# A change to a kernel

A Trainium2 kernel in raw Bass. Each change is traced through the code before it is run; then its result is given, and at the end why.

## The inputs

The reference program's inputs, by name, type and shape:

~~~text
L0_attn_x: float32 [2, 1024, 128]
L0_attn_Wq: float32 [128, 128]
L0_attn_bq: float32 [128]
L0_attn_Wk: float32 [128, 128]
L0_attn_bk: float32 [128]
L0_attn_Wv: float32 [128, 128]
L0_attn_bv: float32 [128]
L0_attn_Wa: float32 [16, 128]
L0_attn_ba: float32 [16]
L0_attn_Wb: float32 [16, 128]
L0_attn_bb: float32 [16]
L0_attn_conv_q: float32 [128, 1, 4]
L0_attn_conv_k: float32 [128, 1, 4]
L0_attn_conv_v: float32 [128, 1, 4]
L0_attn_Wo: float32 [128, 128]
L0_attn_bo: float32 [128]
L0_ffn_w_gate: float32 [352, 128]
L0_ffn_w_up: float32 [352, 128]
L0_ffn_w_down: float32 [128, 352]
L1_attn_Wqkv: float32 [128, 384]
L1_attn_bqkv: float32 [384]
L1_attn_Wproj: float32 [128, 128]
L1_attn_bproj: float32 [128]
L1_ffn_gate_w: float32 [128, 8]
L1_ffn_sh_gate: float32 [128, 256]
L1_ffn_sh_up: float32 [128, 256]
L1_ffn_sh_down: float32 [256, 128]
L1_ffn_rt_gate: float32 [8, 128, 256]
L1_ffn_rt_up: float32 [8, 128, 256]
L1_ffn_rt_down: float32 [8, 256, 128]
~~~

## The kernel

This version passes the check below. Parts that the changes do not touch are left out, as marked.

~~~python
import concourse.bass as bass
from concourse import mybir
from contextlib import ExitStack
F32 = mybir.dt.float32
BF16 = mybir.dt.bfloat16
I32 = mybir.dt.int32
ALU = mybir.AluOpType
ACT = mybir.ActivationFunctionType
AX = mybir.AxisListType
BATCH, SEQ, D = 2, 1024, 128
TOKENS = BATCH * SEQ
P = 128
TILES = TOKENS // P
# ... lines 14 to 21 left out
EXPERTS = 8
SLOTS = TILES + EXPERTS - 1
# ... lines 24 to 26 left out
class Chain:
    def __init__(self, eng, sem):
        self.eng, self.sem, self.n = eng, sem, 0
    def mark(self, instruction):
        instruction.then_inc(self.sem, 1)
        self.n += 1
        return self.n
    def link(self, instruction):
        self.mark(instruction)
        self.eng.wait_ge(self.sem, self.n)
class Kernel:
    def __init__(self, nc, ctx):
        self.nc, self.ctx, self.stage = nc, ctx, 0
# ... lines 40 to 52 left out
    def sb(self, name, shape, dt=F32, ctx=None):
        return (ctx or self.ctx).enter_context(self.nc.sbuf_tensor(name, shape, dt))
    def ps(self, name, shape, dt=F32, ctx=None):
# ... lines 56 to 71 left out
class Norm:
    def __init__(self, k, tag, ctx, xn=None):
# ... lines 74 to 84 left out
    def on_vector_stats(self, ch):
# ... lines 86 to 91 left out
        nc.vector.scalar_tensor_tensor(tmp[:, 4, :], tmp[:, 3, :], D / 4, tmp[:, 2, :], ALU.mult, ALU.add).then_inc(self.s_var, 1)
    def on_scalar(self, act):
        act.preload_act_table(ACT.Sqrt)
        act.wait_ge(self.s_var, 1)
        self.nc.scalar.activation(self.std[:, :], self.tmp[:, 4, :], ACT.Sqrt, bias=self.k.eps[:, 0:1], scale=1.0 / D).then_inc(self.s_std, 1)
# ... lines 97 to 99 left out
    def on_vector_apply(self, dve, at=0, count=TILES):
        dve.wait_ge(self.s_rstd, 1)
        for t in range(at, at + count):
            self.nc.vector.tensor_scalar(self.xn[:, t, :], self.k.x[:, t, :], self.mean[:, t:t + 1],
                                         self.rstd[:, t:t + 1], ALU.subtract, ALU.mult).then_inc(self.s_xn, 1)
class Quant:
    LINKS = 6
    SCALED = 4
    def __init__(self, k, tag, width, ctx, spare=None):
# ... lines 109 to 111 left out
        self.scale = k.sb(f"q_scale{tag}", [P, 2, self.nb], ctx=ctx)
# ... lines 113 to 121 left out
    def on_vector(self, ch, src, slot, s_y, halves=False):
        nc, xs, magic = self.nc, self.xs[:, :], self.magic[:, slot, :]
        ch.link(nc.vector.tensor_reduce(self.amax, self.blocks(src), AX.X, ALU.max, apply_absolute_value=True))
# ... lines 125 to 129 left out
        if not halves:
            nc.vector.scalar_tensor_tensor(self.y[:, slot, :], xs, ONE_BELOW, magic, ALU.mult, ALU.add).then_inc(s_y, 1)
            return
        at = [self.half(s) for s in range(2)]
        nc.vector.scalar_tensor_tensor(self.y[:, slot, at[0]], xs[:, at[0]], ONE_BELOW, magic[:, at[0]], ALU.mult, ALU.add).then_inc(s_y, 1)
        ch.link(nc.vector.scalar_tensor_tensor(self.y[:, slot, at[1]], xs[:, at[1]], ONE_BELOW, magic[:, at[1]], ALU.mult, ALU.add))
        ch.link(nc.vector.tensor_tensor(self.y[:, slot, at[1]], self.y[:, slot, at[1]], magic[:, at[1]], ALU.subtract))
    def on_gpsimd_round(self, slot, at=slice(None)):
# ... lines 138 to 144 left out
class Prepare:
# ... lines 146 to 164 left out
    def on_gpsimd(self, pool):
# ... lines 166 to 168 left out
        nc.gpsimd.affine_select(out=k.ident[:, :], in_=k.ident[:, :], compare_op=ALU.not_equal, fill=1.0,
                                base=0, pattern=[[-1, P]], channel_multiplier=1).then_inc(k.s_ident, 1)
# ... lines 171 to 176 left out
        nc, ch = self.nc, Chain(dve, self.s_dve)
# ... lines 178 to 202 left out
def fp4_ffn(k, tag, a, moe=None, delta=None, causal=None):
# ... lines 204 to 435 left out
HEADS = 16
DH = D // HEADS
TAPS = 4
CHUNK = 32
CHUNKS = SEQ // CHUNK
NC = BATCH * CHUNKS
PAIRS = CHUNK // 2
NORM_EPS = 1e-6
class Delta:
# ... lines 445 to 448 left out
        self.ones = k.sb("ones", [P, 1], ctx=ctx)
        self.pick = k.sb("pick", [P, DH, P], ctx=ctx)
        self.place = k.sb("place", [P, DH, P], ctx=ctx)
# ... lines 452 to 461 left out
    def on_sync(self, sp, w):
# ... lines 463 to 470 left out
        sp.dma_start(self.bo[:, :], w["bo"].to_broadcast([P, P])).then_inc(self.s_w, 16)
    def on_gpsimd(self, pool):
# ... lines 473 to 475 left out
        nc.gpsimd.memset(self.place[:, :, :], 0.0).then_inc(self.s_mask, 1)
        pool.wait_ge(self.s_mask, 2)
        heads = lambda t: t[:, :].rearrange("p (h d) -> p h d", d=DH)
        nc.gpsimd.affine_select(out=heads(self.same_head), in_=heads(self.same_head), compare_op=ALU.is_ge, fill=0.0, base=0,
                                pattern=[[-DH, HEADS], [0, DH]], channel_multiplier=1).then_inc(self.s_mask, 1)
        pool.wait_ge(self.s_mask, 3)
        nc.gpsimd.affine_select(out=heads(self.same_head), in_=heads(self.same_head), compare_op=ALU.is_ge, fill=0.0,
                                base=DH - 1, pattern=[[DH, HEADS], [0, DH]], channel_multiplier=-1).then_inc(self.s_mask, 1)
    def on_vector(self, dve):
        nc, k = self.nc, self.k
        dve.wait_ge(k.s_ident, 2)
        nc.vector.tensor_reduce(self.channel[:, :], k.ident[:, :].rearrange("p (h e) -> p e h", e=DH), AX.X,
                                ALU.add).then_inc(self.s_maskv, 1)
# ... lines 489 to 524 left out
def delta_front(k, delta, kT, decay, nab, bv, qpad, qdiag, xnT):
# ... lines 526 to 528 left out
    GROUP = BANK // P
# ... lines 530 to 535 left out
    with ExitStack() as ctx:
# ... lines 537 to 556 left out
        with nc.Block() as block:
            @block.gpsimd
            def _(pool):
# ... lines 560 to 565 left out
                for m in range(2):
                    nc.gpsimd.tensor_copy(gwide[:, m, :].rearrange("p (h d) -> p h d", d=DH),
                                          delta.gT[:, m, :].unsqueeze(2).to_broadcast([P, HEADS, DH])).then_inc(s_g, 1)
# ... lines 569 to 633 left out
            def _(act):
# ... lines 635 to 657 left out
                for j in range(TAPS):
                    nc.scalar.activation(diag[:, j, :], k.ident[:, :], ACT.Identity, scale=delta.taps[:, V, j:j + 1]).then_inc(s_diag, 1)
# ... lines 660 to 741 left out
def delta_scan(k, delta, hist, qT, kT, decay, nab, bv, s1, qpad, qdiag, xnT):
# ... lines 743 to 748 left out
    UNIT = BANK // 2
    with ExitStack() as ctx:
# ... lines 751 to 781 left out
        with nc.Block() as block:
            @block.gpsimd
            def _(pool):
# ... lines 785 to 790 left out
                def add_first(kind, p):
                    pool.wait_ge(s_dec[kind], p + 1)
                    pool.wait_ge(s_o1[kind], p + 1)
                    nc.gpsimd.tensor_tensor(decayed[:, kind], decayed[:, kind], outer1[:, kind], ALU.add).then_inc(s_added[kind], 1)
                nc.gpsimd.memset(start[:, OWN], 0.0).then_inc(s_init, 1)
                nc.gpsimd.tensor_copy(start[:, THROUGH], delta.channel[:, :].unsqueeze(2).to_broadcast([P, DH, NC])).then_inc(s_init, 1)
                def join_own(p):
                    pool.wait_ge(s_added[OWN], p + 1)
                    pool.wait_ge(s_o2[OWN], p + 1)
                    nc.gpsimd.tensor_tensor(hist[:, OWN, p], decayed[:, OWN], outer2_own[:, :, :], ALU.add).then_inc(s_state[OWN], 1)
# ... lines 801 to 840 left out
            def _(pe):
# ... lines 842 to 878 left out
                def query_sums(first, end):
                    pe.wait_ge(s_taken, 2 * NB)
                    pe.wait_ge(s_square, NSQ * end // TILES)
                    for t in range(first, end):
                        ins = nc.tensor.matmul(query[:, t:t + 1], squares[:, t * P:(t + 1) * P], delta.ones[:, :], start=True, stop=True)
# ... lines 884 to 892 left out
                for p in range(PAIRS):
# ... lines 894 to 902 left out
                    elif p + 1 < PAIRS:
                        for _ in range(3):
                            nc.tensor.matmul(query[:, P:], k.ident[:, :], k.ident[:, :].unsqueeze(1).to_broadcast([P, BANK // P - 1, P]),
# ... lines 906 to 912 left out
            def _(dve):
                def product(kind, p):
                    dve.wait_ge(s_key, p + 1)
                    wait(dve, s_state[kind], p)
                    state = before(kind, p).rearrange("p (a e) n -> p a (e n)", e=HALF).unsqueeze(2)
                    nc.vector.tensor_tensor(prod[:, kind].rearrange("p a t e n -> p a t (e n)"), state.to_broadcast([P, 2, 2, HALF * NC]),
                                            keys[:, p % 2].rearrange("p a t e n -> p a t (e n)"), ALU.mult).then_inc(s_prod[kind], 1)
                def weights(kind, p):
                    two = slice(2 * p, 2 * p + 2)
# ... lines 922 to 925 left out
                    if kind == OWN:
                        u = sums[:, kind, 2]
                        nc.vector.tensor_tensor(u, sums[:, kind, 1], bv[:, two, :], ALU.add).then_inc(s_ub, 1)
                        dve.wait_ge(s_ub, p + 1)
                    nc.vector.tensor_tensor(wt[:, kind, 0:2, :], u[:, 0, :].unsqueeze(1).to_broadcast([P, 2, NC]), ga[:, p],
                                            ALU.mult).then_inc(s_y[kind], 1)
                    dve.wait_ge(s_y[kind], p + 1)
                    nc.vector.tensor_tensor(wt[:, kind, 2, :], u[:, 1, :], wt[:, kind, 0, :], ALU.add).then_inc(s_w[kind], 1)
# ... lines 934 to 941 left out
                def join_through(p):
                    dve.wait_ge(s_o2[THROUGH], p + 1)
                    dve.wait_ge(s_added[THROUGH], p + 1)
                    nc.vector.tensor_tensor(hist[:, THROUGH, p], decayed[:, THROUGH], outer2[:, THROUGH], ALU.add).then_inc(s_state[THROUGH], 1)
# ... lines 946 to 951 left out
                for h in range(2):
                    at = slice(h * DH, (h + 1) * DH)
# ... lines 954 to 967 left out
                nc.vector.tensor_scalar(delta.q_norm[:, 1, :], delta.q_norm[:, 0, :], NORM_EPS, None, ALU.add).then_inc(s_qn, 1)
                dve.wait_ge(s_qn, 1)
                nc.vector.reciprocal(delta.q_scale[:, :], delta.q_norm[:, 1, :])
def delta_starts(k, delta, hist, first, qT, qa, decay, s1, qw, z, zT, za, zw, spare):
# ... lines 972 to 977 left out
    with ExitStack() as ctx:
        ends = spare[:, 0:2 * BATCH * CHUNKS * DH // NC, :].rearrange("p t n -> p (t n)").rearrange(
# ... lines 980 to 982 left out
        S = k.sb("S", [P, 2, BATCH, P], ctx=ctx)
# ... lines 984 to 989 left out
        with nc.Block() as block:
            @block.gpsimd
            def _(pool):
                def query_decays(piece):
                    at, steps = slice(piece * PIECE, (piece + 1) * PIECE), slice(2 * piece * PIECE, 2 * (piece + 1) * PIECE, 2)
# ... lines 995 to 997 left out
                for kind in range(2):
                    nc.gpsimd.tensor_copy(ends[:, :, kind].rearrange("p n b e -> p b n e"), by_chunk[:, kind]).then_inc(s_ends, 1)
# ... lines 1000 to 1039 left out
            def _(dve):
                def weigh_own(n):
# ... lines 1042 to 1046 left out
                    nc.vector.tensor_tensor(to, state, by.unsqueeze(1).to_broadcast([P, DH, NC]), ALU.mult)
                for c in range(CHUNKS - 1):
# ... lines 1049 to 1053 left out
                    nc.vector.tensor_tensor(R[:, (c + 1) % 2], psR[:, c % 2, 0:BATCH],
                                            delta.same_head[:, :].unsqueeze(1).to_broadcast([P, BATCH, P]), ALU.mult).then_inc(s_R, 1)
# ... lines 1056 to 1059 left out
            def _(act):
                def spread(c):
                    if c >= RING:
                        act.wait_ge(s_chain, c - RING + 1)
                    if c >= DIRECT:
                        act.wait_ge(s_ends, 2)
                        nc.scalar.copy(fin[:, c % RING].rearrange("p k b (h e) -> p (k b) h e", e=DH),
                                       ends[:, c].rearrange("p k b e -> p (k b) e").unsqueeze(2).to_broadcast([P, 2 * BATCH, HEADS, DH])
                                       ).then_inc(s_fin, 1)
                    else:
                        for kind in range(2):
                            nc.scalar.copy(fin[:, c % RING, kind].rearrange("p b (h e) -> p b h e", e=DH),
                                           by_chunk[:, kind, :, c, :].unsqueeze(2).to_broadcast([P, BATCH, HEADS, DH])).then_inc(s_fin, 1)
# ... lines 1073 to 1084 left out
def z_group(z, zT, c):
    at = slice(c * BANK // CHUNK, (c + 1) * BANK // CHUNK)
    return (zT[:, :, at].rearrange("p t n -> p n t"), z[:, c * BANK:(c + 1) * BANK].rearrange("p (n t) -> p n t", t=CHUNK))
def z_scaled(pool, k, zT, za, zw, decay, w1, c):
    at = slice(c * BANK // CHUNK, (c + 1) * BANK // CHUNK)
# ... lines 1090 to 1094 left out
def delta_out(k, delta, hist, first, z, kT, decay, w1, qw, zT, za, zw, oT, spare):
    nc = k.nc
    NB = TOKENS // BANK
# ... lines 1098 to 1103 left out
    with ExitStack() as ctx:
        ps = k.ps("out_ps", [P, NB, 2, PAIRS, PERB], ctx=ctx)
        through = k.sb("through", [P, 2, LAST, DH, PERB], ctx=ctx)
        extra = spare[:, 0:8, :].rearrange("p t n -> p (t n)").rearrange("p (a q n) -> p a q n", a=2, q=PAIRS)
# ... lines 1108 to 1111 left out
        def spread(ap, n):
            return ap.unsqueeze(2).to_broadcast([P, n, DH, PERB])
        def columns(c):
            return slice(c * PERB, (c + 1) * PERB)
        with nc.Block() as block:
# ... lines 1117 to 1123 left out
            def _(pe):
                def firsts(c, opens):
                    for e in range(DH):
                        nc.tensor.matmul(ps[:, c, 0], delta.place[:, e, :], first[:, :, e, columns(c)], start=opens and e == 0, stop=False)
                def seconds(kind, c, opens):
                    for e in range(DH):
                        nc.tensor.matmul(ps[:, c, 1], delta.place[:, e, :], hist[:, kind, :, e, columns(c)], start=opens and e == 0, stop=False)
# ... lines 1131 to 1167 left out
            def _(dve):
                for n, c in enumerate(ORDER):
# ... lines 1170 to 1177 left out
                    nc.vector.tensor_tensor(first[:, 1:, :, at], first[:, 1:, :, at], through[:, n % 2], ALU.add).then_inc(s_joined, 1)
                    nc.vector.tensor_tensor(late, late, spread(by_pair(zT[:, :, :])[:, :, 1, at], PAIRS), ALU.mult).then_inc(s_weighed, 1)
                    if n >= 1:
                        dve.wait_ge(s_weighed, n + 1)
                        nc.vector.tensor_tensor(hist[:, 0, :, :, at], hist[:, 0, :, :, at], late, ALU.add).then_inc(s_ready, 1)
# ... lines 1183 to 1186 left out
                    nc.vector.tensor_tensor(extra[:, n % 2, 0], extra[:, n % 2, 0], za[:, 0, at], ALU.add).then_inc(s_extra, 1)
                for n, c in enumerate(ORDER):
                    dve.wait_ge(s_y, n + 1)
                    for t in range(PER_TILE * c, PER_TILE * (c + 1)):
                        ins = nc.vector.scalar_tensor_tensor(k.x[:, t, :], z[:, t * P:(t + 1) * P], delta.q_scale[:, t:t + 1], k.x[:, t, :],
                                                             ALU.mult, ALU.add)
# ... lines 1193 to 1196 left out
            def _(act):
                for c in LATE_Z:
                    nc.scalar.copy(*z_group(z, zT, c)).then_inc(s_z, 1)
                for n, c in enumerate(ORDER):
                    act.wait_ge(s_o, n + 1)
                    to = oT[:, c * BANK:(c + 1) * BANK].rearrange("p (n q t) -> p t q n", t=2, q=PAIRS)
                    for t in range(2):
                        ins = nc.scalar.copy(to[:, t], ps[:, c, t])
# ... lines 1205 to 1210 stand in the diff
        self.shared_gu = k.sb("m_shared_gu", [P, 2, INNER], ctx=ctx)
        self.shared_down = k.sb("m_shared_down", [P, HALVES, D], ctx=ctx)
        self.gu = k.sb("m_gu", [P, EXPERTS, 2 * INNER], ctx=ctx)
        self.down = k.sb("m_down", [P, EXPERTS, HALVES * D], ctx=ctx)
        self.not_yet = k.sb("m_not_yet", [P, P], ctx=ctx)
# ... lines 1216 to 1225 stand in the diff
        self.s_w, self.s_c = k.sem("s_mw"), k.sem("s_mc")
        self.LOADS = 7
    def on_sync(self, k, sp, w):
        sp.dma_start(self.router[:, :], w["gate_w"]).then_inc(self.s_w, 16)
        sp.dma_start(self.shared_gu[:, 0, :], w["sh_gate"]).then_inc(self.s_w, 16)
        sp.dma_start(self.shared_gu[:, 1, :], w["sh_up"]).then_inc(self.s_w, 16)
        sp.dma_start(self.shared_down[:, :, :], w["sh_down"].rearrange("(t p) c -> p t c", p=P)).then_inc(self.s_w, 16)
        for m, name in enumerate(("rt_gate", "rt_up")):
            sp.dma_start(self.gu[:, :, m * INNER:(m + 1) * INNER], w[name].rearrange("e p i -> p e i")).then_inc(self.s_w, 16)
        sp.dma_start(self.down[:, :, :].rearrange("p e (t c) -> p e t c", c=D),
# ... lines 1236 to 1250 stand in the diff
    return dram.rearrange("(p t) c -> p t c", t=TILES)
def moe_ffn(k, moe, rows_dram, result_dram, tag, out=None):
    nc = k.nc
    NB = TOKENS // BANK
    GROUP = BANK // P
    ET = [P, EXPERTS, TILES]
    with ExitStack() as ctx:
        f = lambda name, shape, dt=F32: k.sb(f"{name}{tag}", shape, dt, ctx=ctx)
        ln = Norm(k, tag, ctx)
        xnT = f("xnT", [P, TOKENS])
        xs = f("xs", [P, TILES, D])
# ... lines 1262 to 1276 stand in the diff
        rowsT, silu, h, hT = f("rowsT", [P, 2, P]), f("r_silu", [P, 2, INNER]), f("r_h", [P, 2, INNER]), f("r_hT", [P, 2, INNER])
        back = f("back", [P, TILES, D])
        bank = k.ps(f"m_bank{tag}", [P, 8, BANK], ctx=ctx)
        shared_gu = bank[:, 0:4, :].rearrange("p (h m) c -> p h m c", m=2)
        shared_y = bank[:, 4:6, :]
        logits, counts, numbers = bank[:, 6, :], bank[:, 7, :], bank[:, 6, 0:2 * SLOTS]
        gu, tph, y, tpx = bank[:, 0:2, :], bank[:, 2:4, :], bank[:, 4:6, :], bank[:, 6:8, :]
        names = ("s_ndve", "s_ntp", "s_xnT", "s_lg", "s_top", "s_score", "s_hot", "s_cnt", "s_rdve", "s_xs", "s_kept", "s_slot", "s_number", "s_lane",
                 "s_found", "s_filled", "s_source", "s_target", "s_which", "s_sgu", "s_ssilu", "s_sh", "s_sy", "s_sres")
        (s_ndve, s_tp, s_xnT, s_lg, s_top, s_score, s_hot, s_cnt, s_dve, s_xs, s_kept, s_slot, s_number, s_lane, s_found, s_filled, s_source,
# ... lines 1287 to 1289 left out
        s_rows = [k.sem(f"s_rows{j}{tag}") for j in range(SLOTS)]
        s_back = [k.sem(f"s_back{n}{tag}") for n in range(4)]
        te = logits[:, 0:TILES * EXPERTS].rearrange("p (t e) -> p t e", e=EXPERTS)
        within, totals = (counts[:, n * BANK // 2:n * BANK // 2 + TILES * EXPERTS].rearrange("p (e t) -> p e t", t=TILES) for n in range(2))
        flat = lambda ap: ap.rearrange("p e t -> p (e t)")
        by_tile = lambda t: t[:, :, :].rearrange("p e t -> p t e")
        wide = lambda t, shape: t.unsqueeze(2).to_broadcast(shape)
        with nc.Block() as block:
            @block.sync
            def _(sp):
                for g in range(NB):
                    sp.wait_ge(s_xs, GROUP * (g + 1))
                    sp.dma_start(by_partition(rows_dram)[:, GROUP * g:GROUP * (g + 1), :], xs[:, GROUP * g:GROUP * (g + 1), :]).then_inc(s_kept, 16)
                sp.wait_ge(s_stored, 16 * SLOTS)
                for g in range(4):
                    sp.dma_start(back[:, 4 * g:4 * g + 4, :], by_partition(result_dram[0:TOKENS, :])[:, 4 * g:4 * g + 4, :]).then_inc(s_back[g], 16)
                if out is not None:
                    for g in range(4):
                        sp.wait_ge(s_added, g + 1)
                        sp.dma_start(out.rearrange("b (t p) c -> p (b t) c", p=P)[:, 4 * g:4 * g + 4, :], k.x[:, 4 * g:4 * g + 4, :]
                                     ).then_inc(s_out, 16)
# ... lines 1311 to 1319 stand in the diff
                    nc.gpsimd.indirect_dma_start(out=rows[:, j, :], out_offset=None, in_=rows_dram[:, :],
                                                 in_offset=bass.IndirectOffsetOnAxis(ap=source[:, j:j + 1], axis=0)).then_inc(s_rows[j], 16)
                pool.wait_ge(s_target, 1)
                for j in range(SLOTS):
                    pool.wait_ge(s_res, j + 1)
# ... lines 1325 to 1328 left out
            def _(pe):
                def turn(g):
                    for t in range(GROUP * g, GROUP * (g + 1)):
                        pe.wait_ge(ln.s_xn, t + 1)
                        ins = nc.tensor.transpose(shared_gu[:, g // 2, g % 2, (t % GROUP) * P:(t % GROUP + 1) * P], ln.xn[:, t, :], k.ident[:, :])
                    ins.then_inc(s_tp, 1)
                def route(g):
                    pe.wait_ge(s_xnT, g + 1)
                    for t in range(GROUP * g, GROUP * (g + 1)):
                        ins = nc.tensor.matmul(logits[:, t * EXPERTS:(t + 1) * EXPERTS], xnT[:, t * P:(t + 1) * P],
                                               moe.router[:, :], start=True, stop=True)
                    ins.then_inc(s_lg, 1)
                def count():
                    pe.wait_ge(s_hot, 1)
                    hot = flat(onehot[:, :, :])
                    for n, to in enumerate((moe.not_yet, moe.ones)):
                        ins = nc.tensor.matmul(counts[:, n * BANK // 2:n * BANK // 2 + TILES * EXPERTS], to[:, :], hot, start=True, stop=True)
                    ins.then_inc(s_cnt, 1)
# ... lines 1347 to 1354 stand in the diff
                    return nc.tensor.matmul(shared_gu[:, half, m, :], moe.shared_gu[:, m, half * P:(half + 1) * P],
                                            xnT[:, c * BANK:(c + 1) * BANK], start=True, stop=True)
                def shared_gate_up(c, half):
                    if c >= 1:
                        pe.wait_ge(s_sh, HALVES * (c - 1) + half + 1)
# ... lines 1360 to 1362 left out
                def shared_project(c):
# ... lines 1364 to 1366 left out
                    for t in range(GROUP):
                        for half in range(HALVES):
                            ins = nc.tensor.matmul(shared_y[:, c % 2, t * D:(t + 1) * D], shared_hT[:, half, t * P:(t + 1) * P],
                                                   moe.shared_down[:, half, :], start=(half == 0), stop=(half == HALVES - 1))
# ... lines 1371 to 1378 left out
                def gate_up(j):
# ... lines 1380 to 1384 left out
                    nc.tensor.matmul(gu[:, j % 2, :], rowsT[:, j % 2, :], moe.gu[:, bass.ds(owner[j], 1), :],
# ... lines 1386 to 1393 left out
                def down(j, e):
# ... lines 1395 to 1399 left out
                    for t in range(HALVES):
                        ins = nc.tensor.matmul(y[:, j % 2, 0:D], hT[:, j % 2, t * P:(t + 1) * P],
                                               moe.down[:, bass.ds(e, 1), t * D:(t + 1) * D], start=(t == 0), stop=(t == HALVES - 1))
                    ins.then_inc(s_y, 1)
                def expert_of(j):
                    return pe.value_load(which[0:1, j:j + 1], min_val=0, max_val=EXPERTS - 1)
# ... lines 1406 to 1408 left out
                pe.wait_ge(moe.s_w, moe.LOADS * 16)
# ... lines 1410 to 1433 left out
                for j in range(SLOTS):
                    if j + 1 < SLOTS:
                        gate_up(j + 1)
                    if j + 2 < SLOTS:
# ... lines 1438 to 1442 left out
                down(SLOTS - 1, owner.pop(SLOTS - 1))
                if out is None:
                    pe.wait_ge(s_stored, 16 * SLOTS)
                    keep_busy(k, gu[:, 0, :], 5)
            @block.scalar
            def _(act):
# ... lines 1449 to 1472 left out
                act.preload_act_table(ACT.Silu)
                shared_act(1)
                act.wait_ge(s_score, 1)
                for t in range(TILES):
# ... lines 1477 to 1483 stand in the diff
                columns(1)
                for j in range(SLOTS):
                    act.wait_ge(s_gu, j + 1)
                    if j >= 2:
                        act.wait_ge(s_h, j - 1)
                    nc.scalar.activation(silu[:, j % 2, :], gu[:, j % 2, 0:INNER], ACT.Silu).then_inc(s_silu, 1)
                    if j + 2 < SLOTS:
# ... lines 1491 to 1493 left out
            def _(dve):
# ... lines 1495 to 1501 left out
                def shared_residual(c):
                    dve.wait_ge(s_sy, c + 1)
                    xr = k.x[:, GROUP * c:GROUP * (c + 1), :].rearrange("p t c -> p (t c)")
                    nc.vector.scalar_tensor_tensor(xr, shared_y[:, c % 2, :], 0.5, xr, ALU.mult, ALU.add).then_inc(s_sres, 1)
                def chosen_expert():
                    dve.wait_ge(s_lg, NB)
                    nc.vector.tensor_reduce(top[:, :], te, AX.X, ALU.max).then_inc(s_top, 1)
                    dve.wait_ge(s_top, 1)
                    ch.link(nc.vector.tensor_tensor(eq[:, :, :], te, wide(top[:, :], [P, TILES, EXPERTS]), ALU.is_equal))
                    ch.link(nc.vector.tensor_tensor(ordered[:, :, :], eq[:, :, :],
                                                    moe.falling[:, :].unsqueeze(1).to_broadcast([P, TILES, EXPERTS]), ALU.mult))
                    ch.link(nc.vector.tensor_reduce(first[:, :], ordered[:, :, :], AX.X, ALU.max))
                    nc.vector.tensor_tensor(by_tile(onehot), ordered[:, :, :], wide(first[:, :], [P, TILES, EXPERTS]),
                                            ALU.is_equal).then_inc(s_hot, 1)
                def sorted_place():
# ... lines 1517 to 1542 stand in the diff
                    dve.wait_ge(s_filled, 1)
                    nc.vector.tensor_scalar(source[:, :], filled[:, :], -1.0, 0.0, ALU.add, ALU.max).then_inc(s_source, 1)
                def targets():
# ... lines 1546 to 1552 stand in the diff
                    nc.vector.tensor_copy(which[:, :], owner2[:, :]).then_inc(s_which, 1)
                def result(j):
                    dve.wait_ge(s_y, j + 1)
                    nc.vector.tensor_copy(results[:, j, :], y[:, j % 2, 0:D]).then_inc(s_res, 1)
                ln.on_vector_stats(Chain(dve, s_ndve))
# ... lines 1558 to 1573 left out
                for j in range(SLOTS):
# ... lines 1575 to 1580 left out
                result(SLOTS - 2)
                result(SLOTS - 1)
                for g in range(4):
                    dve.wait_ge(s_back[g], 16)
                    xr = k.x[:, 4 * g:4 * g + 4, :].rearrange("p t c -> p (t c)")
                    nc.vector.scalar_tensor_tensor(xr, back[:, 4 * g:4 * g + 4, :].rearrange("p t c -> p (t c)"), 0.5, xr,
                                                   ALU.mult, ALU.add).then_inc(s_added, 1)
# ... lines 1588 to 1591 left out
PARTS = 3
# ... lines 1593 to 1595 left out
ROWS = [[slot for first, end in ranges for slot in range(first, end)] for ranges in STORED]
# ... lines 1597 to 1600 left out
SCALE = float(DH) ** -0.5
# ... lines 1602 to 1625 left out
    at, out = 0, []
# ... lines 1627 to 1631 left out
def half_of(u, half):
    out = []
    for j, par, f, o, n in pieces_of(u)[1]:
        low, high = (0, BANK) if half is None else (half * BANK // 2, (half + 1) * BANK // 2)
        low, high = max(o, low), min(o + n, high)
        if low < high:
            out.append((j, par, f + (low - o) // P, low, high - low))
# ... lines 1639 to 1655 left out
def ring_table():
# ... lines 1657 to 1663 left out
    place = {x: n for n, x in enumerate(order)}
    return {x: (n % SLOTS_ST, order[n - SLOTS_ST] if n >= SLOTS_ST else None) for x, n in place.items()}
class CausalWeights:
    LOADS = 6
    def __init__(self, k, ctx):
# ... lines 1669 to 1671 left out
        self.wide = k.sb("c_wide", [P, 2, D], ctx=ctx)
        self.s_w = k.sem("s_cw")
    def on_sync(self, sp, w):
# ... lines 1675 to 1677 left out
        sp.dma_start(self.wide[:, 0, :], w["bqkv"][2 * D:].rearrange("(a n) -> a n", a=1).to_broadcast([P, D])).then_inc(self.s_w, 16)
        sp.dma_start(self.wide[:, 1, :], w["bproj"].rearrange("(a n) -> a n", a=1).to_broadcast([P, D])).then_inc(self.s_w, 16)
        sp.dma_start(self.proj[:, :], w["wproj"]).then_inc(self.s_w, 16)
def causal_attention(k, weights, parts_dram, tag="_c"):
    nc = k.nc
    NB = TOKENS // BANK
# ... lines 1684 to 1686 left out
    with ExitStack() as ctx:
# ... lines 1688 to 1690 left out
        wqkv, wp, bias, wide = weights.qkv, weights.proj, weights.bias, weights.wide
# ... lines 1692 to 1696 left out
        xnT = k.sb("xnT_c", [P, TOKENS], ctx=ctx)
# ... lines 1698 to 1704 left out
        ones = k.sb("c_ones", [PARTS, SEQ], BF16, ctx=ctx)
# ... lines 1706 to 1738 left out
        def first_head(eng, m, b):
            eng.wait_ge(s_lo, 4 * b + m + 3)
            o = HALFP * b
            for slot in ORDER[m]:
                eng.dma_start((QA, KA)[m][o:o + DH, 0, :], parts[0:P:HEADS, m, slot, b * SEQ:(b + 1) * SEQ]).then_inc(s_gat[0], 16)
                o += DH
        def gather(eng, g, m):
            h0, h1 = GROUPS[g]
            for b in range(BATCH):
                o, at = HALFP * b, slice(b * SEQ, (b + 1) * SEQ)
# ... lines 1749 to 1757 left out
        with nc.Block() as block:
            @block.sync
            def _(sp):
                sp.wait_ge(s_ones, 1)
                for b in range(BATCH):
                    o = HALFP * b + MAXROW
                    sp.dma_start(KA[o:o + PARTS, :, :], ones[:, :].unsqueeze(1).to_broadcast([PARTS, HEADS, SEQ])).then_inc(s_fill, 16)
# ... lines 1765 to 1788 left out
                rows = outs = ended = 0
                for u in range(-1, HEADS * NST + 1):
                    while rows < rows_due(u):
                        send_rows(rows)
                        while ended < outs:
                            send_out(ended, range(1, 4))
                            ended += 1
# ... lines 1796 to 1802 left out
                    while rows == HEADS and ended < outs:
                        send_out(ended, range(1, 4))
                        ended += 1
            @block.gpsimd
            def _(pool):
                nc.gpsimd.memset(ones[:, :], 1.0).then_inc(s_ones, 1)
# ... lines 1809 to 1817 left out
                nc.gpsimd.tensor_copy(sel[:, :, :, :], k.ident[:, :].rearrange("p (h s) -> p s h", s=DH).unsqueeze(3).to_broadcast(
                    [P, DH, HEADS, DH])).then_inc(s_set, 1)
                pool.wait_ge(s_set, 4)
                for n, base in enumerate((0, HALFP, -HALFP)):
                    nc.gpsimd.affine_select(out=shifted[:, n, :], in_=zb[:, :], compare_op=ALU.not_equal, fill=1.0, base=base,
                                            pattern=[[-1, P]], channel_multiplier=1).then_inc(s_set, 1)
                    nc.gpsimd.affine_select(out=shifted[:, 3 + n, :], in_=zb[:, :], compare_op=ALU.is_ge, fill=MASKED, base=base,
                                            pattern=[[-1, P]], channel_multiplier=1).then_inc(s_set, 1)
                pool.wait_ge(s_set, 10)
                for n, t in enumerate((idm, future)):
                    for half, s, shift in ((0, 0, 0), (0, 1, 1), (1, 0, 2), (1, 1, 0)):
                        at = slice(HALFP * half, HALFP * (half + 1))
# ... lines 1830 to 1834 left out
                def add_bias():
                    pool.wait_ge(s_w, 6 * 16)
                    pool.wait_ge(ln.s_xn, TILES)
                    nc.gpsimd.tensor_tensor(k.x[:, :, :], k.x[:, :, :], wide[:, 1, :].unsqueeze(1).to_broadcast([P, TILES, D]),
                                            ALU.add).then_inc(s_bias, 1)
                def split(h):
# ... lines 1841 to 1848 left out
                    nc.gpsimd.tensor_tensor(q[:, :, 0, :], nm, z, ALU.add).then_inc(s_split, 1)
                    pool.wait_ge(s_split, 4 * h + 2)
                    nc.gpsimd.tensor_tensor(lf, nm, q[:, :, 0, :], ALU.subtract).then_inc(s_split, 1)
                    pool.wait_ge(s_split, 4 * h + 3)
                    nc.gpsimd.tensor_tensor(q[:, :, 1, :], lf, z, ALU.add).then_inc(s_split, 1)
                    pool.wait_ge(s_split, 4 * h + 4)
                    nc.gpsimd.tensor_tensor(q[:, :, 2, :], lf, q[:, :, 1, :], ALU.subtract).then_inc(s_ms, 1)
                def causal(u):
                    _, pieces = pieces_of(u)
                    starts = [pieces[m][3] + P * (PLACE[pieces[m][0]] // 2 - pieces[m][2]) for m in MASKS[u % NST]]
                    if starts:
                        pool.wait_ge(s_pt, u + 1)
                        for n, at in enumerate(starts):
                            diag = PT[:, u % PRING, :, at:at + P]
                            ins = nc.gpsimd.affine_select(out=diag, in_=diag, compare_op=ALU.is_ge, fill=0.0, base=0,
                                                          pattern=[[0, BATCH], [1, P]], channel_multiplier=-1)
# ... lines 1865 to 1875 left out
            def _(dve):
# ... lines 1877 to 1879 left out
                def low(n):
                    dve.wait_ge(s_mid, n + 1)
                    hi, mid, lo = SLOT[n % 2]
                    nc.vector.tensor_tensor(part(n, lo), rest[:, n % RING, :], part(n, mid),
                                            ALU.subtract).then_inc(s_lo, 1)
                for n in range(NQK):
# ... lines 1886 to 1889 left out
                    nc.vector.scalar_tensor_tensor(rest[:, n % RING, :], bank[:, 4 + n % RING, :], bias[:, m:m + 1],
                                                   part(n, SLOT[m][0]), ALU.add, ALU.subtract).then_inc(s_rest, 1)
# ... lines 1892 to 1895 left out
                for g in range(4):
                    dve.wait_ge(s_v, g + 1)
                    b, j0 = g * 4 // QT, g * 4 % QT
                    nc.vector.tensor_tensor(V[:, b, j0:j0 + 4, :, 0:DH], bank[:, g, :].rearrange("p (j h d) -> p j h d", j=4, d=DH),
                                            wide[:, 0, :].rearrange("p (h d) -> p h d", d=DH).unsqueeze(1).to_broadcast([P, 4, HEADS, DH]),
                                            ALU.add).then_inc(s_vcopy, 1)
                dve.wait_ge(s_fresh, 1 + 2 * HALFQ)
                for m in range(HEADS * NMX):
# ... lines 1904 to 1907 left out
                    nc.vector.tensor_reduce(blockmax[:, h % 2, :, HALFQ * n:HALFQ * (n + 1)],
                                            slot_of((1, m)).rearrange("p b (n c) -> p b n c", c=P), AX.X, ALU.max, negate=True).then_inc(s_nm, 1)
# ... lines 1910 to 1929 left out
            def _(act):
# ... lines 1931 to 1936 left out
                for n in range(NQK):
# ... lines 1938 to 1941 left out
                    nc.scalar.activation(part(n, SLOT[m][0]), bank[:, 4 + r, :], ACT.Identity, bias=bias[:, m:m + 1]).then_inc(s_hi, 1)
# ... lines 1943 to 1957 left out
                for u in range(-1, HEADS * NST + 1):
                    if 0 <= u < HEADS * NST:
# ... lines 1960 to 1962 left out
                        nc.scalar.activation(PT[:, u % PRING, :, :], slot_of((0, u)), ACT.Exp, scale=SCALE).then_inc(s_pt, 1)
# ... lines 1964 to 1976 left out
            def _(pe):
# ... lines 1978 to 2008 left out
                def max_item(m):
# ... lines 2010 to 2015 left out
                    for n, end in zip(starts, starts[1:] + [HALFQ]):
                        i, spot = blocks[n]
# ... lines 2018 to 2101 left out
def build_program(nc, a, out):
    with ExitStack() as ctx:
# ... lines 2104 to 2112 left out
        moe = Moe(k, ctx)
# ... lines 2114 to 2149 left out
~~~

## The check

Each version is built for the chip and then run in the instruction-level simulator with its race detector on. The run must end, and the outputs must be finite and agree with the reference within bounds. A version can fail by a data race, a semaphore race, a deadlock, NaN or inf, wrong values, a read of memory that it has not written, or a refusal by the build. The simulator fills memory that was never written with NaN and refuses most reads of bytes that still belong to an earlier tile.

## Change 1, to the kernel above

~~~diff
--- before.py
+++ after.py
@@ -1205,6 +1205,9 @@
                     ins.then_inc(s_copied, 1)
 INNER = 256
 HALVES = INNER // P
+UNIT = 1.0 / P
+BELOW_HALF = 255.0 / 512.0
+TO_WHOLE = 1.5 * 2.0 ** 23
 class Moe:
     def __init__(self, k, ctx):
         self.router = k.sb("m_router", [P, EXPERTS], ctx=ctx)
@@ -1216,10 +1219,11 @@
         self.going = k.sb("m_going", [P, EXPERTS, TILES], ctx=ctx)
         self.ones = k.sb("m_ones", [P, P], ctx=ctx)
         self.falling = k.sb("m_falling", [P, EXPERTS], ctx=ctx)
-        self.full = k.sb("m_full", [P, TILES], ctx=ctx)
+        self.to_whole = k.sb("m_to_whole", [P, EXPERTS], ctx=ctx)
+        self.bounds = k.sb("m_bounds", [P, EXPERTS + 1], ctx=ctx)
         self.slot = k.sb("m_slot", [P, SLOTS], ctx=ctx)
-        self.edge = k.sb("m_edge", [P, SLOTS], ctx=ctx)
-        self.lane = k.sb("m_lane", [P, P], BF16, ctx=ctx)
+        self.slots = k.sb("m_slots", [P, SLOTS, TILES], BF16, ctx=ctx)
+        self.lanes = k.sb("m_lanes", [P, P, TILES], BF16, ctx=ctx)
         self.spare = k.sb("m_spare", [P, SLOTS], ctx=ctx)
         self.row = k.sb("m_row", [P, 1], ctx=ctx)
         self.ordinal = k.sb("m_ordinal", [P, TILES], BF16, ctx=ctx)
@@ -1236,15 +1240,22 @@
                      w["rt_down"].rearrange("e (t p) c -> p e t c", p=P)).then_inc(self.s_w, 16)
     def on_gpsimd(self, k, pool):
         nc = k.nc
-        nc.gpsimd.memset(self.ones[:, :], 1.0)
+        nc.gpsimd.memset(self.ones[:, :], UNIT)
+        nc.gpsimd.memset(self.to_whole[:, :], -TO_WHOLE)
+        nc.gpsimd.memset(self.bounds[:, :], 0.0)
         nc.gpsimd.memset(self.not_yet[:, :], 0.0).then_inc(self.s_c, 1)
         nc.gpsimd.memset(self.going[:, :, :], 1.0).then_inc(self.s_c, 1)
         pool.wait_ge(self.s_c, 2)
-        nc.gpsimd.affine_select(out=self.not_yet[:, :], in_=self.not_yet[:, :], compare_op=ALU.is_gt, fill=-1.0,
+        nc.gpsimd.affine_select(out=self.not_yet[:, :], in_=self.not_yet[:, :], compare_op=ALU.is_gt, fill=-UNIT,
                                 base=0, pattern=[[1, P]], channel_multiplier=-1)
         nc.gpsimd.memset(self.going[:, :, 0:1].rearrange("p e t -> p (e t)"), 0.0)
-        for t, base, step, by_partition in ((self.falling, EXPERTS, -1, 0), (self.full, 0, P, 0), (self.slot, 0, 1, 0), (self.edge, 0, P, 0),
-                                            (self.lane, 0, 1, 0), (self.spare, TOKENS + 1, P, 1), (self.row, 0, 1, TILES), (self.ordinal, 1, 1, 0)):
+        for t, base, step in ((self.slots, 0, 1), (self.lanes, -255, 4)):
+            ins = nc.gpsimd.iota(t[:, :, :], pattern=[[step, t.shape[1]], [0, TILES]], base=base, channel_multiplier=0,
+                                 allow_small_or_imprecise_dtypes=True)
+        ins.then_inc(self.s_c, 1)
+        pool.wait_ge(self.s_c, 3)
+        nc.gpsimd.tensor_scalar(self.lanes[:, :, :], self.lanes[:, :, :], 1.0 / 512.0, None, ALU.mult)
+        for t, base, step, by_partition in ((self.falling, EXPERTS, -1, 0), (self.slot, 0, 1, 0), (self.spare, TOKENS + 1, P, 1), (self.row, 0, 1, TILES), (self.ordinal, 1, 1, 0)):
             nc.gpsimd.iota(t[:, :], pattern=[[step, t.shape[1]]], base=base, channel_multiplier=by_partition,
                            allow_small_or_imprecise_dtypes=True)
 def by_partition(dram):
@@ -1262,15 +1273,15 @@
         shared_silu, shared_hT = f("sh_silu", [P, 2, BANK]), f("sh_hT", [P, 2, BANK])
         top, score, first, spot = (f(n, [P, TILES]) for n in ("top", "score", "first", "spot"))
         eq, ordered = f("eq", [P, TILES, EXPERTS]), f("ordered", [P, TILES, EXPERTS])
-        onehot, upto, rank, place, picked, more = (f(n, ET) for n in ("onehot", "upto", "rank", "place", "picked", "more"))
-        needed, ends, begins = (f(n, [P, EXPERTS]) for n in ("needed", "ends", "begins"))
+        onehot, upto, rank, place, picked = (f(n, ET) for n in ("onehot", "upto", "rank", "place", "picked"))
+        needed, ends, begins = f("needed", [P, EXPERTS]), moe.bounds[:, 1:], moe.bounds[:, 0:EXPERTS]
         ended = f("ended", [P, SLOTS, EXPERTS])
         owner, owner2 = f("owner", [P, SLOTS]), f("owner2", [P, SLOTS])
         which = f("which", [P, SLOTS], I32)
-        low, high, whole = f("low", [P, TILES]), f("high", [P, TILES]), f("whole", [P, TILES], I32)
-        in_slot = f("in_slot", [P, TILES, SLOTS])
-        number = f("number", [P, TILES, 2, SLOTS], BF16)
-        in_lane = f("in_lane", [P, TILES, P], BF16)
+        low, high = f("low", [P, TILES], BF16), f("high", [P, TILES], BF16)
+        in_slot = f("in_slot", [P, SLOTS, TILES], BF16)
+        number = f("number", [P, 2, SLOTS, TILES], BF16)
+        in_lane = f("in_lane", [P, P, TILES], BF16)
         filled, vacant = f("filled", [P, SLOTS]), f("vacant", [P, SLOTS])
         source, target = f("source", [P, SLOTS], I32), f("target", [P, SLOTS], I32)
         rows, results = f("rows", [P, SLOTS, D]), f("results", [P, SLOTS, D])
@@ -1311,9 +1322,6 @@
                     sp.wait_ge(s_out, 4 * 16)
             @block.gpsimd
             def _(pool):
-                pool.wait_ge(s_slot, 1)
-                nc.gpsimd.tensor_tensor(number[:, :, 1, :], in_slot[:, :, :], wide(moe.ordinal[:, :], [P, TILES, SLOTS]), ALU.mult
-                                        ).then_inc(s_number, 1)
                 pool.wait_ge(s_kept, 16 * NB)
                 pool.wait_ge(s_source, 1)
                 for j in range(SLOTS):
@@ -1347,8 +1355,8 @@
                 def token_numbers():
                     pe.wait_ge(s_number, 2)
                     for t in range(TILES):
-                        pe.wait_ge(s_lane, t // GROUP + 1)
-                        ins = nc.tensor.matmul(numbers, in_lane[:, t, :], number[:, t].rearrange("p a s -> p (a s)"),
+                        pe.wait_ge(s_lane, t // (TILES // 2) + 1)
+                        ins = nc.tensor.matmul(numbers, in_lane[:, :, t], number[:, :, :, t].rearrange("p a s -> p (a s)"),
                                                start=(t == 0), stop=(t == TILES - 1))
                     ins.then_inc(s_found, 1)
                 def shared_product(c, half, m):
@@ -1477,7 +1485,7 @@
                     nc.scalar.activation(xs[:, t, :], ln.xn[:, t, :], ACT.Identity, scale=score[:, t:t + 1]).then_inc(s_xs, 1)
                 shared_act(2)
                 act.wait_ge(s_slot, 1)
-                nc.scalar.activation(number[:, :, 0, :], in_slot[:, :, :], ACT.Identity, scale=moe.row[:, 0:1]).then_inc(s_number, 1)
+                nc.scalar.activation(number[:, 0], in_slot[:, :, :], ACT.Identity, scale=moe.row[:, 0:1]).then_inc(s_number, 1)
                 for n in range(HALVES + 1, NB * HALVES):
                     shared_act(n)
                 columns(0)
@@ -1517,26 +1525,24 @@
                     dve.wait_ge(s_cnt, 1)
                     dve.wait_ge(s_hot, 1)
                     ch.link(nc.vector.tensor_tensor_scan(flat(upto[:, :, :]), flat(moe.going[:, :, :]), flat(totals), 0.0, ALU.mult, ALU.add))
+                    ch.link(nc.vector.tensor_scalar(needed[:, :], upto[:, :, TILES - 1], BELOW_HALF, TO_WHOLE, ALU.add, ALU.add))
                     ch.mark(nc.vector.tensor_tensor(rank[:, :, :], upto[:, :, :], within, ALU.add))
-                    ch.link(nc.vector.tensor_tensor(more[:, :, :], wide(upto[:, :, TILES - 1], ET),
-                                                    moe.full[:, :].unsqueeze(1).to_broadcast(ET), ALU.is_gt))
-                    ch.link(nc.vector.tensor_reduce(needed[:, :], more[:, :, :], AX.X, ALU.add))
-                    ch.link(nc.vector.tensor_tensor_scan(ends[:, :], moe.ones[:, 0:EXPERTS], needed[:, :], 0.0, ALU.mult, ALU.add))
-                    ch.link(nc.vector.tensor_tensor(begins[:, :], ends[:, :], needed[:, :], ALU.subtract))
-                    ch.link(nc.vector.scalar_tensor_tensor(place[:, :, :], wide(begins[:, :], ET), float(P), rank[:, :, :], ALU.mult, ALU.add))
+                    ch.link(nc.vector.tensor_tensor_scan(ends, needed[:, :], moe.to_whole[:, :], 0.0, ALU.add, ALU.add))
+                    ch.link(nc.vector.scalar_tensor_tensor(place[:, :, :], wide(begins, ET), -BELOW_HALF, rank[:, :, :], ALU.add, ALU.add))
                     ch.link(nc.vector.tensor_tensor(picked[:, :, :], place[:, :, :], onehot[:, :, :], ALU.mult))
                     ch.link(nc.vector.tensor_reduce(spot[:, :], by_tile(picked), AX.X, ALU.add))
                 def slot_and_lane():
-                    ch.link(nc.vector.tensor_copy(whole[:, :], spot[:, :]))
-                    ch.link(nc.vector.tensor_scalar(whole[:, :], whole[:, :], -P, None, ALU.bitwise_and))
-                    ch.link(nc.vector.tensor_copy(high[:, :], whole[:, :]))
+                    ch.link(nc.vector.tensor_scalar(high[:, :], spot[:, :], TO_WHOLE, -TO_WHOLE, ALU.add, ALU.add))
+                    nc.vector.tensor_tensor(in_slot[:, :, :], moe.slots[:, :, :], high[:, :].unsqueeze(1).to_broadcast([P, SLOTS, TILES]),
+                                            ALU.is_equal).then_inc(s_slot, 1)
                     ch.link(nc.vector.tensor_tensor(low[:, :], spot[:, :], high[:, :], ALU.subtract))
-                    nc.vector.tensor_tensor(in_slot[:, :, :], wide(high[:, :], [P, TILES, SLOTS]),
-                                            moe.edge[:, :].unsqueeze(1).to_broadcast([P, TILES, SLOTS]), ALU.is_equal).then_inc(s_slot, 1)
-                    for t in range(TILES):
-                        ins = nc.vector.tensor_scalar(in_lane[:, t, :], moe.lane[:, :], low[:, t:t + 1], None, ALU.is_equal)
-                        if t % GROUP == GROUP - 1:
-                            ins.then_inc(s_lane, 1)
+                    dve.wait_ge(s_slot, 1)
+                    nc.vector.tensor_tensor(number[:, 1], in_slot[:, :, :], moe.ordinal[:, :].unsqueeze(1).to_broadcast([P, SLOTS, TILES]),
+                                            ALU.mult).then_inc(s_number, 1)
+                    for g in range(2):
+                        at = slice(g * TILES // 2, (g + 1) * TILES // 2)
+                        nc.vector.tensor_tensor(in_lane[:, :, at], moe.lanes[:, :, at], low[:, at].unsqueeze(1).to_broadcast(
+                            [P, P, TILES // 2]), ALU.is_equal).then_inc(s_lane, 1)
                 def sources():
                     dve.wait_ge(s_found, 1)
                     nc.vector.tensor_reduce(filled[:, :], numbers.rearrange("p (a s) -> p s a", a=2), AX.X, ALU.add).then_inc(s_filled, 1)
@@ -1546,7 +1552,7 @@
                     ch.link(nc.vector.scalar_tensor_tensor(vacant[:, :], filled[:, :], 0.0, moe.spare[:, :], ALU.is_equal, ALU.mult))
                     nc.vector.scalar_tensor_tensor(target[:, :], filled[:, :], -1.0, vacant[:, :], ALU.add, ALU.add).then_inc(s_target, 1)
                 def slot_experts():
-                    ch.link(nc.vector.tensor_tensor(ended[:, :, :], ends[:, :].unsqueeze(1).to_broadcast([P, SLOTS, EXPERTS]),
+                    ch.link(nc.vector.tensor_tensor(ended[:, :, :], ends.unsqueeze(1).to_broadcast([P, SLOTS, EXPERTS]),
                                                     wide(moe.slot[:, :], [P, SLOTS, EXPERTS]), ALU.is_le))
                     ch.link(nc.vector.tensor_reduce(owner[:, :], ended[:, :, :], AX.X, ALU.add))
                     ch.link(nc.vector.tensor_scalar(owner2[:, :], owner[:, :], EXPERTS - 1.0, None, ALU.min))
~~~

### Trace

1. Hunks in order.
 - Module constants: `UNIT` = 1/128, `BELOW_HALF` = 255/512, `TO_WHOLE` = 12582912.
 - `Moe` buffers: `full`, `edge` and `lane` go. `to_whole` [128,8], `bounds` [128,9], `slots` bf16 [128,23,16] and `lanes` bf16 [128,128,16] come.
 - `on_gpsimd`: `ones` becomes 1/128 and the fill -1/128. Two 3-D iotas, a third `s_c` increment and wait, and an in-place scale are added.
 - `moe_ffn` buffers: `more` and `whole` go. `ends` and `begins` become views of `bounds`. `low`, `high` and `in_slot` become bf16, and `number` and `in_lane` put tiles innermost.
 - Pool loses its `s_slot` wait and its `number` product.
 - PE: `s_lane` threshold and operand slices change.
 - ACT: writes `number[:, 0]`.
 - DVE: new arithmetic in `sorted_place` and `slot_and_lane`. `ends` loses its index in `slot_experts`.

2. Pool constants. `not_yet` and `going` each add 1 to `s_c`, and the `lanes` iota adds the third, so `pool.wait_ge(self.s_c, 3)` is met by all three and by nothing fewer. The following `tensor_scalar` reads only `lanes`, whose iota carries that increment. The `slots` iota has no increment, but nothing in this function reads it. The Trainium skill's GPSIMD page says consecutive Pool instructions are no barrier between cores; here the read of `lanes` stays in its own partitions and is waited for anyway.

3. Are the bf16 constants exact? The `lanes` iota gives -255 + 4i: -255 at i=0, 1 at i=64, 253 at i=127. All magnitudes are at most 255, so they fit the eight significant bits of bf16. Multiplying by 1/512 only moves the exponent. `slots` holds 0 to 22. Both broadcast over 16 tiles by step 0, and the shapes [128,128,16] and [128,23,16] match their patterns.

4. Does `UNIT` collide with `UNIT = BANK // 2`? That assignment is inside `delta_scan`, so it is local there. `on_gpsimd` reads the module name. No printed later line rebinds it.

5. Counts. `not_yet[p, m]` stays 0 where m > p and is -1/128 where m <= p. The product with `onehot` gives minus the number of p >= m, over 128. `totals` gives tile counts over 128. The scan over `going`, which is 0 at t=0 of each expert, gives an inclusive prefix. `rank` = inclusive prefix minus those at or after m, that is, the exclusive rank over 128. Every value is a multiple of 1/128 up to 16, exact in fp32.

6. `needed` = (n/128 + 255/512) + 12582912. Spacing of fp32 there is 1.
 - n=0: 0.498 rounds to 0.
 - n=1: 0.506 rounds to 1.
 - n=128: 1.498 rounds to 1.
 - n=129: 1.506 rounds to 2.
 - n=2048: 16.498 rounds to 16.
 That is the ceiling of n/128. It rests on the rounding of the intermediate sum to fp32, and the Trainium skill's VectorE page gives the engine's compute as fp32 internally. The result is stored fp32 in any case, so this step rounds at the write.

7. The scan for `ends`. By the old use, with `moe.ones` multiplying the state and `needed` added, the form is (data0 op0 state) op1 data1. Now it is (needed + state) + (-12582912). With state 3 and needed 12582912+2, the sum is 12582917, below 2^24 and exact, then 5. The largest state is at most 23. `ends` goes to `bounds[:, 1:]`, [128,8]. `begins` is `bounds[:, 0:8]`, whose column 0 comes from the Pool memset and is never overwritten, and whose columns 1 to 7 are the preceding ends. So `begins` is the exclusive prefix.

8. Ordering in `sorted_place`. `upto` is linked before `needed` reads it; `needed` is linked before the scan. `rank` is only marked, yet the link on `ends` waits for the chain's full count, which contains the `rank` increment. `place` therefore reads a finished `rank` and a finished `bounds`. `picked` and `spot` are linked in turn. The VectorE page's warning about same-engine reads after writes is met at each edge.

9. `place` = (begins - 255/512) + rank. All are multiples of 1/512 below 32, exact. `picked` keeps the chosen expert and zeroes the other seven, so `spot` = b + r/128 - 255/512.

10. `high`. For r = 128q + l, the fraction is l/128 - 255/512. At l=0 it is -0.498 and at l=127 it is 0.494; both round to b+q. For b=0, r=0 the first sum is 12582911.502, which rounds to 12582912, giving 0. This needs a rounding between the two ALU operations; an fp32 pipeline gives it. `high` is at most 22, exact in bf16.

11. `low` = (4l - 255)/512, odd numerator of magnitude at most 255, exact in bf16. It equals `lanes[i]` only at i = l. So `is_equal` is exact, and a rounding suspicion does not survive.

12. `slot_and_lane` order. `high` is linked; `in_slot` carries `s_slot`. The `low` link waits for the chain and `dve.wait_ge(s_slot, 1)` covers `in_slot` before the ordinal product reads it. `in_slot` and its inputs are [128,23,16]; `high.unsqueeze(1)` gives [128,1,16] broadcast. `ordinal` is bf16 [128,16], values 1 to 16, broadcast alike. All operands are SBUF.

13. `number`. ACT writes plane 0, DVE plane 1, disjoint. Each adds 1 to `s_number`, and `pe.wait_ge(s_number, 2)` needs both. Pool no longer adds, so the total stays 2. ACT values are 16p up to 2032, seven significant bits, exact in bf16.

14. `in_lane` in halves. g=0 covers tiles 0:8, g=1 covers 8:16. PE waits `t // 8 + 1`: t=0 and t=7 need 1, t=8 and t=15 need 2, and DVE supplies 2. Could PE at t=3 race with the g=1 write? PE reads elements i*16+3, and DVE writes i*16+8 to i*16+15. The address ranges interleave, but no byte is shared. `low` was complete before both halves.

15. Matmul operands. `in_lane[:, :, t]` is [128,128] with step 16 elements, within the range quoted for fast weight load. `number[:, :, :, t]` has steps 368 and 16; 23*16 = 368, so `(a s)` merges to 46 columns. Output is 46 columns in bank 6. One group runs with start at t=0 and stop at t=15. DVE's last reads of the logits there precede `s_hot` and hence `s_number`.

16. Reading back. `numbers[lane, a*23+s]` keeps its layout, and the sum is 16p + t + 1, as `sources` expects from `by_partition` row order.

17. Pool's removed wait. `in_slot` is no longer read by Pool, and the gather still waits `s_kept` and `s_source`. No increment is left missing: `s_slot` keeps its ACT waiter and now has a DVE waiter.

18. `slot_experts`: `ends.unsqueeze(1)` is [128,1,8] broadcast to [128,23,8], compared with `slot`. `ends` was linked long before.

19. Space. Resident bytes per partition grow by 4096+736+32+36 less 64+92+256, that is 4488. `moe_ffn` itself shrinks by over 1 KiB. The growth stands during attention, whose totals are in left-out lines and cannot be formed.

20. Other users of `moe.ones`, `full`, `edge` or `lane` are not visible; the printed uses are all converted. The cross-block ordering of the Pool constants also lies in left-out lines.

21. Weighing. Arithmetic is exact at both ends, and semaphore totals agree. The riskiest access is PE reading `in_lane[:, :, t]` while DVE fills the other half, closed by `pe.wait_ge(s_lane, t // (TILES // 2) + 1)` and disjoint elements. The residual risk is the 4.4 KiB of resident space and the builder's acceptance of the new Pool forms. The forecast is a pass.

Verdict before the run: it passes the check (chance of passing: 86 in 100).

### Result

The version passed the check.

## Why change 1 passed

A near version failed with a data race:

~~~text
RaceCondition: Single-core race (core 0)
READ(needed_m1) without proper synchronization with prior op WRITE(needed_m1) which is DVE instruction #725, but this READ is only synchronized with DVE instructions through #724.
Prior Instruction I-5912 : DVE TensorScalarPtr wait:S[s_rdve_m1]>=4 out=[dt.float32@needed_m1_set:[[8, 128], [1, 8]]] in=[dt.float32@upto_m1_set+15:[[128, 128], [16, 8]], 0.498046875, 12582912] op0=AluOpType.add reverse0=False op1=AluOpType.add reverse1=False apply_transpose=False is_tensor_scalar_addr=False is_scalar_tensor_tensor=False is_tensor_tensor_scan=False negate_second_output=False  update:S[s_rdve_m1]++1
[cut]
~~~

From that version to this one:

~~~diff
--- before.py
+++ after.py
@@ -1526,5 +1526,5 @@
                     dve.wait_ge(s_hot, 1)
                     ch.link(nc.vector.tensor_tensor_scan(flat(upto[:, :, :]), flat(moe.going[:, :, :]), flat(totals), 0.0, ALU.mult, ALU.add))
-                    ch.mark(nc.vector.tensor_scalar(needed[:, :], upto[:, :, TILES - 1], BELOW_HALF, TO_WHOLE, ALU.add, ALU.add))
+                    ch.link(nc.vector.tensor_scalar(needed[:, :], upto[:, :, TILES - 1], BELOW_HALF, TO_WHOLE, ALU.add, ALU.add))
                     ch.mark(nc.vector.tensor_tensor(rank[:, :, :], upto[:, :, :], within, ALU.add))
                     ch.link(nc.vector.tensor_tensor_scan(ends, needed[:, :], moe.to_whole[:, :], 0.0, ALU.add, ALU.add))
~~~

The easiest place to break is `needed` in `sorted_place`. `tensor_scalar` writes it, the independent `rank` instruction follows, and then `tensor_tensor_scan(ends, needed[:, :], ...)` reads it on the same engine. In this version `needed` goes through `ch.link`, which increments `s_rdve` and then waits for that count before anything later on DVE issues. `rank` may stay at `ch.mark`, because the link on `ends` waits for the chain's whole count before `place` reads `rank`.

The near version differs only in `ch.mark` for `needed`, which adds the increment without a wait. Its message names DVE instruction #725, the `TensorScalarPtr` writing `needed_m1`, with the read synchronized only through #724. The message prints no reader; it is likely the `ends` scan, the next instruction that reads `needed`. The write itself waited `S[s_rdve_m1]>=4`, the link on `upto`.

The deciding rule is the message's: an instruction between writer and reader gives no synchronization. The VectorE page agrees that a same-engine read after a write needs a semaphore, but also reports that one intervening DVE op removed the measured stale read, and `rank` is such an op. So harm on a chip from the near version is not shown (not run).

The trace in hindsight. The forecast was right. Step 8 decided it: "`needed` is linked before the scan", and the link on `ends` covers the merely marked `rank`. That is exactly the edge the near version lacks. Recounted: resident growth is 4900 - 412 = 4488 bytes, `moe_ffn` shrinks by 1440, the `number` step is 23*16 = 368, and `lanes` runs from -255 to 253. Step 6 first says that its ceiling rests on rounding the intermediate sum; it does not, since that sum is exact and the rounding comes at the second add and the fp32 write, as the step's last sentence says. Step 19 (space) and step 20 (cross-block order of the Pool constants) rested on left-out lines. The result settles both for the build and the simulator, as it does the builder's acceptance of the new Pool forms; the rounding between the two ALU operations in step 10 is settled only there, not for the chip.

To carry over. When a rewrite shortens a same-engine chain and places an independent instruction between a producer and its reader, check that a wait covering the producer's increment stands before the reader; a `ch.mark` alone supplies none.
